# A change to a kernel

A Trainium2 kernel in raw Bass. Each change is traced through the code before it is run; then its result is given, and at the end why.

## The inputs

From the reference program:

~~~python
kernel_name = 'mk_conv_preact_d1_conv_nhwc768_r4_1a7e5a'
~~~

The reference program's inputs, by name, type and shape:

~~~text
x: float32 [2, 16, 32, 192]
L0_conv_wq: float32 [192, 192]
L0_conv_bq: float32 [192]
L0_conv_wk: float32 [192, 192]
L0_conv_bk: float32 [192]
L0_conv_wv: float32 [192, 192]
L0_conv_bv: float32 [192]
L0_conv_wo: float32 [192, 192]
L0_conv_bo: float32 [192]
L0_conv_attn_biases: float32 [12, 2]
L0_conv_ln1_g: float32 [192]
L0_conv_ln1_b: float32 [192]
L0_conv_ln3_g: float32 [192]
L0_conv_ln3_b: float32 [192]
L0_conv_w1: float32 [192, 768]
L0_conv_b1: float32 [768]
L0_conv_w2: float32 [768, 192]
L0_conv_b2: float32 [192]
~~~

## The kernel

This version passes the check below.

~~~python
import concourse.bass as bass
from concourse import mybir
from contextlib import ExitStack
fp32 = mybir.dt.float32
fp32r = mybir.dt.float32r
int32 = mybir.dt.int32
ALU = mybir.AluOpType
ACT = mybir.ActivationFunctionType
AX = mybir.AxisListType
P = 128
B, C, S, D = 2, 16, 32, 192
T = C * S
NT = T // P
NH, HD = 12, 16
F = 768
NF = F // P
GROUPS, GW = 32, D // 32
GJ = 4
NG = NH // GJ
EPS = 1e-5
KA, KB = P, D - P
DQK = 2 * D
ROW_BIAS, ROW_MAX, ROWS = 64, 98, 100
VW = 32
COL = {}
_at = 0
for _name, _n in (("ident", P), ("cos", NT * 4), ("sin", NT * 4), ("nsin", NT * 4), ("g1", 2), ("c1", 2), ("g3", 2), ("c3", 2), ("b1", NF), ("qscale", 1), ("low", 1), ("ca", 1), ("cb", 1), ("ab0", NH), ("ab1", NH)):
    COL[_name] = (_at, _at + _n)
    _at += _n
NSMALL = _at
NW = 3 * D + D + F
NWS = 3 * D + F
NROW = 3 * D + D + D
NPROB = 12
PER = GJ * NT
EXP_LAG = 24
PV_BANK, FILL_BANKS, EXP_BANKS, MAX_BANKS = 0, (1, 2), (3, 4), (5, 6, 7)
def schedule():
    head = [("sum", 0, 0), ("gn", 0, 0), ("centre", 0, 0), ("sum", 0, 1), ("gn", 0, 1), ("var", 0, 0), ("scale", 0, 0)]
    head += [("stats1", 0, t) for t in range(NT)] + [("wbias", 0, 0), ("wsplit", 0, 0), ("wbias", 0, 2)]
    head += [("z1", 0, t) for t in range(NT)] + [("norm1", 0, c) for c in range(2)]
    head += [("sum", 1, 0), ("low1", 0, 0), ("low1", 0, 1), ("wbias", 0, 1), ("gn", 1, 0), ("centre", 1, 0)]
    head += [("proj", 0, 0), ("proj", 0, 1), ("sum", 1, 1), ("proj", 0, 2), ("proj", 0, 3), ("gn", 1, 1)]
    head += [("tr_qk", 0, 0), ("tr_qk", 0, 1), ("var", 1, 0), ("tr_qk", 0, 2)]
    head += [("stack", 0, i) for i in range(4)]
    slots = {}
    def put(k, *steps):
        slots.setdefault(k, []).extend(steps)
    units = NH * NT
    for k in range(B * units):
        b, u = divmod(k, units)
        put(k, ("max", b, u))
        if u % PER == PER - 1:
            put(k, ("split", b, u // PER))
            put(k + 2, ("maxrow", b, u // PER))
        put(EXP_LAG + k, ("exp", b, u))
        put(EXP_LAG + k + 2, ("pv", b, u))
        if u % PER == PER - 1 and k < B * units - 1:
            put(EXP_LAG + k + 5, ("tr_o", b, u // PER))
    fill = [(1, ("stack", 0, 4)), (2, ("stack", 0, 5)), (3, ("stack", 0, 6)), (4, ("stack", 0, 7)),
            (3, ("proj", 0, NT)), (6, ("proj", 0, NT + 1)), (14, ("wsplit", 0, 1)), (0, ("scale", 1, 0)),
            (16, ("norm1", 1, 0)), (17, ("norm1", 1, 1)), (16, ("low1", 1, 0)), (17, ("low1", 1, 1)),
            (36, ("proj", 1, NT)), (39, ("proj", 1, NT + 1))]
    fill += [(7 + t, ("stats1", 1, t)) for t in range(NT)] + [(12 + t, ("z1", 1, t)) for t in range(NT)]
    fill += [(19 + 2 * n, ("proj", 1, n)) for n in range(NT)] + [(29 + 2 * n, ("tr_qk", 1, n)) for n in range(NG)]
    done = EXP_LAG + units
    fill += [(done + 16, ("tr_attn", 0, 0)), (done + 18, ("tr_attn", 0, 1)), (done + 21, ("out", 0, 0)),
             (done + 24, ("out", 0, 1)), (done + 38, ("norm3", 0, 0)), (done + 39, ("low3", 0, 0)),
             (done + 40, ("norm3", 0, 1)), (done + 41, ("low3", 0, 1))]
    fill += [(done + 26 + t, ("stats3", 0, t)) for t in range(NT)] + [(done + 32 + t, ("z3", 0, t)) for t in range(NT)]
    for k, step in fill:
        put(k, step)
    middle = sorted(((k, step) for k in slots for step in slots[k]), key=lambda at: at[0])
    up0, up1 = ([("up", b, n) for n in range(NF)] for b in range(B))
    tail = (up0[:2] + [("tr_o", B - 1, NG - 1)] + up0[2:3] + [("tr_attn", 1, c) for c in range(2)] + up0[3:5]
            + [("out", 1, n) for n in range(2)] + up0[5:] + [("stats3", 1, t) for t in range(NT)]
            + [("z3", 1, t) for t in range(NT)] + [("down", 0, n) for n in range(2)]
            + [("norm3", 1, 0), ("norm3", 1, 1), ("low3", 1, 0), ("low3", 1, 1)] + up1 + [("down", 1, n) for n in range(2)])
    return head, middle, tail
HEAD, SLOTS, TAIL = schedule()
MIDDLE = [step for _, step in SLOTS]
STEPS = HEAD + MIDDLE + TAIL
LATER = {"act": {"norm1": 1, "tr_qk": 1, "maxrow": 1, "pv": 1, "tr_attn": 1, "norm3": 1, "stack": 1},
         "dve": {"proj": 1, "tr_qk": 2, "low1": 2, "low3": 2, "tr_o": 2, "out": 2}}
def order(engine):
    return HEAD + [step for _, step in sorted(SLOTS, key=lambda at: at[0] + LATER[engine].get(at[1][0], 0))] + TAIL
GROUP_LIST = [(b, g) for b in range(B) for g in range(NG)]
FILLING = ("wbias", "gn", "norm1", "norm3", "proj", "tr_qk", "stack", "maxrow", "pv", "tr_o", "tr_attn", "out", "up", "down")
def banks():
    bank, turn, before, last = {}, {}, {}, {}
    for part in (HEAD, MIDDLE, TAIL):
        n = 0
        for step in part:
            kind, b, i = step
            if kind not in FILLING:
                continue
            if kind == "pv" and i % PER:
                for table in (bank, turn):
                    table[step] = table[(kind, b, i - 1)]
                continue
            if part is MIDDLE and kind == "pv":
                k = PV_BANK
            else:
                k = FILL_BANKS[n % 2] if part is MIDDLE else n % 8
                n += 1
            bank[step] = k
            before[step] = last.get(k)
            turn[step] = turn[last[k]] + 1 if k in last else 1
            last[k] = step
    return bank, turn, before
BANK, TURN, BEFORE = banks()
HEAD_LAST = {BANK[s]: s for s in HEAD if s in BANK}
LOAD_AFTER = {}
for _b, _h in ((_b, _h) for _b in range(B) for _h in range(NH) if _b or _h >= GJ):
    _need = [("tr_qk", _b, _h // GJ)]
    if _b:
        _need.append(("exp", 0, PER * (_h // GJ) + PER - GJ + _h % GJ))
    LOAD_AFTER.setdefault(max(_need, key=STEPS.index), []).append((_b, _h))
NTH = {}
for _s in STEPS:
    NTH[_s] = 1 + sum(1 for t in NTH if t[0] == _s[0])
for _s in STEPS:
    if _s[0] == "pv":
        NTH[_s] = NG * _s[1] + _s[2] // PER + 1
def build(nc, x, small, wa, wb, w2, rows, keyrows, out):
    ctx = ExitStack()
    with ctx:
        def sb(name, shape, dt=fp32):
            return ctx.enter_context(nc.sbuf_tensor(name, shape, dt))
        def sem(name):
            return ctx.enter_context(nc.semaphore(name))
        x_sb = sb("x_sb", [P, B, NT, D])
        y_sb = sb("y_sb", [P, B, NT, D])
        small_sb = sb("small_sb", [P, NSMALL])
        wa_sb = sb("wa_sb", [KA, NW])
        wb_sb = sb("wb_sb", [P, NW])
        wa_h = sb("wa_h", [KA, NWS], fp32r)
        wa_l = sb("wa_l", [KA, NWS], fp32r)
        wb_h = sb("wb_h", [P, NWS], fp32r)
        wb_l = sb("wb_l", [P, NWS], fp32r)
        w2_sb = sb("w2_sb", [P, NF, D])
        rows_sb = sb("rows_sb", [P, NROW])
        keyrows_sb = sb("keyrows_sb", [P, T])
        mean_w = sb("mean_w", [P, P])
        squares = sb("squares", [P, NT, D])
        y_out = squares
        sums = sb("sums", [P, GROUPS])
        z_sb = sb("z_sb", [P, NT, D])
        n1 = [sb(f"n1_{k}", [P, T], fp32r) for k in ("high", "low", "rest")]
        n3 = [sb(f"n3_{k}", [P, T], fp32r) for k in ("high", "low", "rest")]
        at_a, at_b = wa_sb[:, 0:T], wb_sb[0:KB, 0:T]
        qk_sb = sb("qk_sb", [P, NT, 2 * NH, HD])
        rot = sb("rot", [P, 2, 2, 2 * NH, 2, 4])
        v_sb = sb("v_sb", [P, B, NT, NH, VW])
        qk_h = sb("qk_h", [P, 3, T], fp32r)
        qk_l = sb("qk_l", [P, 3, T], fp32r)
        q_st = sb("q_st", [P, NH, T], fp32r)
        k_st = sb("k_st", [P, NH, T], fp32r)
        probs = sb("probs", [P, NPROB, T])
        negmax = sb("negmax", [P, NT, GJ])
        negmax_p = sb("negmax_p", [P, NT, 2, GJ])
        maxrow = sb("maxrow", [2 * GJ, T], fp32r)
        o_sb = keyrows_sb
        b1_sb = sb("b1_sb", [P, NF])
        sq = sb("sq", [P, GROUPS])
        rec = sb("rec", [P, NT, GJ])
        spare = qk_sb[:, :, :, :].rearrange("p t h d -> p (t h d)").rearrange("p (a t c) -> p a t c", a=2, t=NT)
        attn, flat = spare[:, 0], spare[:, 1]
        hid_sb = sb("hid_sb", [P, B, NF, T])
        sel = n3[0:2]
        stat_g = sb("stat_g", [P, 2, GROUPS])
        stat = sb("stat", [P, NT, 6])
        mv = sb("mv", [P, NT, 2])
        newton = sb("newton", [P, 2, GROUPS])
        rstd = sb("rstd", [P, NT])
        pool_v = sb("pool_v", [P, GROUPS])
        half = sb("half", [P, GROUPS])
        coef = sb("coef", [P, 4, NH])
        ps = [ctx.enter_context(nc.psum_tensor(f"bank{i}", [P, T], fp32))[:, :] for i in range(8)]
        scr = nc.dram_tensor("qk_scratch", (B, NG, 2 * GJ, 3 * HD, T), fp32, kind="Internal").ap()
        x_in = [sem(f"x_in{b}") for b in range(B)]
        small_in = sem("small_in")
        key_in = sem("key_in")
        w_in = sem("w_in")
        w2_in = sem("w2_in")
        rows_in = sem("rows_in")
        filled = [sem(f"filled{i}") for i in range(8)]
        const_ok = sem("const_ok")
        v_ones = sem("v_ones")
        centred = sem("centred")
        stats_ok = sem("stats_ok")
        rstd_ok = sem("rstd_ok")
        eps_ok = sem("eps_ok")
        squared = sem("squared")
        vars_ok = sem("vars_ok")
        gn_ok = sem("gn_ok")
        z_ok = sem("z_ok")
        n1h_ok = sem("n1h_ok")
        n1l_ok = sem("n1l_ok")
        n3h_ok = sem("n3h_ok")
        n3l_ok = sem("n3l_ok")
        at_ok = sem("at_ok")
        wh_ok = [sem(f"wh_ok{i}") for i in range(2)]
        wl_ok = [sem(f"wl_ok{i}") for i in range(2)]
        w_scaled = sem("w_scaled")
        wbias_ok = sem("wbias_ok")
        summed = sem("summed")
        std_ok = sem("std_ok")
        proj_ok = sem("proj_ok")
        rope_ok = [sem(f"rope_ok{t}") for t in range(NT)]
        h_ok = sem("h_ok")
        l_ok = sem("l_ok")
        scr_ok = [sem(f"scr_ok{c}") for c in range(3)]
        st_ok = [sem(f"st_ok{h}") for h in range(NH)]
        st_const = sem("st_const")
        st_bias = sem("st_bias")
        coef_ok = sem("coef_ok")
        max_filled = sem("max_filled")
        max_ok = sem("max_ok")
        split_ok = sem("split_ok")
        mrow_ok = sem("mrow_ok")
        st_max = [sem(f"st_max{g}") for g in range(NG)]
        exp_filled = sem("exp_filled")
        exp_ok = sem("exp_ok")
        o_ok = sem("o_ok")
        attn_ok = sem("attn_ok")
        flat_ok = sem("flat_ok")
        ybo_ok = sem("ybo_ok")
        xb2_ok = sem("xb2_ok")
        res_ok = sem("res_ok")
        hid_ok = sem("hid_ok")
        out_ok = sem("out_ok")
        stored = sem("stored")
        pool_v_ok = sem("pool_v_ok")
        rot_ok = [sem(f"rot_ok{e}") for e in range(2)]
        sel_ok = sem("sel_ok")
        stacked = sem("stacked")
        pv_used = sem("pv_used")
        dve_chain = sem("dve_chain")
        block = ctx.enter_context(nc.Block())
        read = {"wbias": wbias_ok, "norm1": n1l_ok, "tr_attn": at_ok, "norm3": n3l_ok, "proj": proj_ok, "tr_qk": l_ok, "stack": stacked,
                "maxrow": mrow_ok, "pv": o_ok, "tr_o": attn_ok, "out": flat_ok, "up": hid_ok, "down": out_ok}
        def wait_read(eng, step):
            kind, b, n = step
            if kind == "gn":
                eng.wait_ge((centred, vars_ok)[n], b + 1)
            else:
                eng.wait_ge(read[kind], NTH[step])
        def wait_filled(eng, step):
            eng.wait_ge(filled[BANK[step]], TURN[step])
        def col(name, rows_=slice(None)):
            return small_sb[rows_, COL[name][0]:COL[name][1]]
        def view(ap, *dims):
            return bass.AP(tensor=ap.tensor, offset=ap.offset, ap=[list(ap.ap[0]), *[list(d) for d in dims]])
        def work(step):
            return ps[BANK[step]]
        WRITES = 48
        ROPES = ([(0, 1), (0, 3)], [(0, 0), (0, 2)] + [(1, t) for t in range(NT)])
        def rope(eng, e, b, n):
            times = ROPES[e].index((b, n))
            before = ROPES[e][times - 1] if times else None
            eng.wait_ge(proj_ok, (NT + 2) * b + n + 1)
            low, high = qk_sb[:, n, :, 0:4], qk_sb[:, n, :, 8:12]
            both = view(qk_sb[:, n], [HD, 2 * NH], [HD // 2, 2], [1, 4])
            own, partner = rot[:, e, 0], rot[:, e, 1]
            at = slice(4 * n, 4 * n + 4)
            if before:
                eng.wait_ge(rope_ok[before[1]], before[0] + 1)
            eng.tensor_tensor(own, both, view(col("cos")[:, at], [0, 2 * NH], [0, 2], [1, 4]), ALU.mult)\
               .then_inc(rot_ok[e], 1)
            eng.tensor_tensor(partner[:, :, 0, :], high, view(col("nsin")[:, at], [0, 2 * NH], [1, 4]), ALU.mult)\
               .then_inc(rot_ok[e], 1)
            eng.tensor_tensor(partner[:, :, 1, :], low, view(col("sin")[:, at], [0, 2 * NH], [1, 4]), ALU.mult)\
               .then_inc(rot_ok[e], 1)
            eng.wait_ge(rot_ok[e], 3 * (times + 1))
            eng.tensor_tensor(both, own, partner, ALU.add).then_inc(rope_ok[n], 1)
        def wait_stacks(eng, b, h):
            if b == 0 and h < GJ:
                eng.wait_ge(stacked, 2 * (h + 1))
            else:
                eng.wait_ge(st_ok[h], 32 * (b + (h >= GJ)))
        def wait_pv(eng, i):
            g, u = divmod(i, PER)
            if u == PER - 1:
                wait_filled(eng, ("pv", g // NG, PER * (g % NG) + u))
            else:
                eng.wait_ge(pv_used, (PER - 1) * g + u + 1)
        PIECES = ((0, 3 * D, 0, col("g1")), (4 * D, 4 * D + F, 3 * D, col("g3")))
        def weights_low(eng, which):
            lo, hi, at, gain = PIECES[which]
            for w, high, dst, c in ((wa_sb, wa_h, wa_l, 0), (wb_sb, wb_h, wb_l, 1)):
                eng.wait_ge(wh_ok[which], c + 1)
                eng.scalar_tensor_tensor(out=dst[:, at:at + hi - lo], in0=w[:, lo:hi], scalar=gain[:, c:c + 1],
                                         in1=high[:, at:at + hi - lo].bitcast(fp32),
                                         op0=ALU.mult, op1=ALU.subtract).then_inc(wl_ok[which], 1)
        def scale(eng, b):
            eng.wait_ge(squared, b + 1)
            yv = view(y_sb[:, b], [D, NT], [GW, GROUPS], [1, GW])
            eng.tensor_tensor(yv, yv, view(stat_g[:, 1, :], [0, NT], [1, GROUPS], [0, GW]), ALU.mult)\
               .then_inc(gn_ok, 1)
        @block.sync
        def _(sp):
            tokens = "b (v c) s d -> b (c s) v d"
            xv, ov = x.rearrange(tokens, v=NT), out.rearrange(tokens, v=NT)
            sp.dma_start(x_sb[:, 0], xv[0]).then_inc(x_in[0], 16)
            sp.dma_start(wa_sb[:], wa).then_inc(w_in, 16)
            for half_ in range(2):
                sp.dma_start(wb_sb[KB * half_:KB * (half_ + 1), :], wb).then_inc(w_in, 16)
            sp.dma_start(rows_sb[:], rows.partition_broadcast(P)).then_inc(rows_in, 16)
            sp.dma_start(x_sb[:, 1], xv[1]).then_inc(x_in[1], 16)
            sp.dma_start(keyrows_sb[ROW_BIAS:ROWS, :], keyrows).then_inc(key_in, 16)
            sp.dma_start(w2_sb[:], w2).then_inc(w2_in, 16)
            sp.wait_ge(key_in, 16)
            sp.dma_start(k_st[ROW_BIAS:ROWS, :, :].bitcast(fp32),
                         view(keyrows_sb[ROW_BIAS:ROWS, :], [0, NH], [1, T])).then_inc(st_const, 16)
            def load_head(b, h):
                sp.wait_ge(scr_ok[h // GJ], WRITES * (b + (h >= GJ)))
                if b:
                    sp.wait_ge(exp_ok, PER * (h // GJ) + PER - GJ + h % GJ + 1)
                for st, at, step_, start in ((q_st, h % GJ, 0, 1), (k_st, GJ + h % GJ, 1, 0)):
                    src = scr[b, h // GJ, at, HD * start:HD * (start + 1), :]
                    src = bass.AP(tensor=src.tensor, offset=src.offset, ap=[[step_ * HD * T, 2], [T, 2 * HD], [1, T]])
                    sp.dma_start(st[0:ROW_BIAS, h, :].bitcast(fp32), src).then_inc(st_ok[h], 16)
            for step in STEPS:
                kind, b, n = step
                if kind == "tr_qk" and (b or n):
                    for src, ok, row, first in ((qk_h, h_ok, 1, 0), (qk_l, l_ok, 2, 0), (qk_l, l_ok, 0, GJ)):
                        sp.wait_ge(ok, NG * b + n + 1)
                        sp.dma_start(scr[b, n, first:, HD * row:HD * (row + 1), :],
                                     src[HD * first:P, n, :].bitcast(fp32)).then_inc(scr_ok[n], 16)
                for lb, lh in LOAD_AFTER.get(step, []):
                    load_head(lb, lh)
                if kind == "maxrow":
                    sp.wait_ge(mrow_ok, NG * b + n + 1)
                    for part in range(2):
                        dst = q_st[ROW_MAX + part:ROW_MAX + part + 1, GJ * n:GJ * (n + 1), :].bitcast(fp32)
                        sp.dma_start(dst, maxrow[GJ * part:GJ * (part + 1), :].bitcast(fp32)).then_inc(st_max[n], 16)
                if kind == "down":
                    sp.wait_ge(out_ok, 2 * b + n + 1)
                    sp.dma_start(ov[b][:, 2 * n:2 * n + 2], y_out[:, 2 * n:2 * n + 2, :]).then_inc(stored, 16)
            sp.wait_ge(stored, 16 * 2 * B)
        @block.gpsimd
        def _(pool):
            pool.memset(mean_w[:], 1.0 / (T * GW)).then_inc(const_ok, 1)
            pool.memset(v_sb[:], 1.0).then_inc(v_ones, 1)
            pool.memset(half[:], -0.5).then_inc(eps_ok, 1)
            pool.wait_ge(rows_in, 16)
            pool.wait_ge(eps_ok, 1)
            rstds = 0
            for part in range(2):
                pool.memset(sel[part][:].bitcast(fp32), 0.0).then_inc(sel_ok, 1)
            pool.wait_ge(sel_ok, 2)
            pool.wait_ge(small_in, 16)
            for part, k, first, apart, times in ((0, 0, 0, 2, 2), (1, 0, 1, 2, 2), (0, 1, 1, 1, 2), (1, 1, 0, 3, 2)):
                dst = view(sel[part][:, 64 * k + HD * first:], [2 * 64, GJ], [HD * apart, times], [1, HD])
                src = view(col("ident")[:, GJ * HD * k:], [HD, GJ], [0, times], [1, HD])
                pool.tensor_copy(dst, src).then_inc(sel_ok, 1)
            def rsqrt(dst, var, n):
                v = pool_v[:, 0:n]
                pool.tensor_scalar(v, var, EPS, None, ALU.add).then_inc(pool_v_ok, 1)
                pool.wait_ge(pool_v_ok, rstds + 1)
                pool.tensor_tensor(dst, v, half[:, 0:n], ALU.pow).then_inc(rstd_ok, 1)
                pool.wait_ge(rstd_ok, rstds + 1)
            for step in STEPS:
                kind, b, n = step
                if step == ("var", 1, 0):
                    pool.wait_ge(vars_ok, b + 1)
                    rsqrt(stat_g[:, 1, :], stat_g[:, 0, :], GROUPS)
                    rstds += 1
                if step == ("scale", 1, 0):
                    scale(pool, b)
                if step == ("wsplit", 0, 1):
                    lo, hi, at, gain = PIECES[1]
                    pool.wait_ge(wbias_ok, 3)
                    for c, (w, high, dst) in enumerate(((wa_sb, wa_h, wa_l), (wb_sb, wb_h, wb_l))):
                        pool.wait_ge(wh_ok[1], c + 1)
                        pool.tensor_scalar(w[:, lo:hi], w[:, lo:hi], gain[:, c:c + 1], None, ALU.mult)\
                            .then_inc(w_scaled, 1)
                        pool.wait_ge(w_scaled, c + 1)
                        pool.tensor_tensor(dst[:, at:at + hi - lo], w[:, lo:hi], high[:, at:at + hi - lo].bitcast(fp32),
                                           ALU.subtract).then_inc(wl_ok[1], 1)
                if kind == "proj" and (b, n) in ROPES[1]:
                    rope(pool, 1, b, n)
                if kind in ("stats1", "stats3") and n == NT - 1:
                    pool.wait_ge(stats_ok, b + 1 + (B if kind == "stats3" else 0))
                    rsqrt(rstd[:], mv[:, :, 1], NT)
                    rstds += 1
                if step in (("norm1", 1, 1), ("tr_qk", 1, NG - 1)):
                    b = int(kind == "tr_qk")
                    pool.wait_ge(centred, b + 1)
                    b2r = view(rows_sb[:, NROW - D:NROW], [0, NT], [1, D])
                    pool.tensor_tensor(x_sb[:, b], x_sb[:, b], b2r, ALU.add).then_inc(xb2_ok, 1)
                    pool.wait_ge(z_ok, NT * (b + 1))
                    bor = view(rows_sb[:, 3 * D:4 * D], [0, NT], [1, D])
                    pool.tensor_tensor(y_sb[:, b], y_sb[:, b], bor, ALU.add).then_inc(ybo_ok, 1)
                if kind == "z3" and n == 0:
                    pool.wait_ge(flat_ok, 2 * b + 2)
                    pool.wait_ge(xb2_ok, b + 1)
                    pool.tensor_tensor(x_sb[:, b], flat, x_sb[:, b], ALU.add).then_inc(res_ok, 1)
        @block.scalar
        def _(act):
            act.dma_start(small_sb[:], small).then_inc(small_in, 16)
            def weights_high(which):
                act.wait_ge(small_in, 16)
                lo, hi, at, gain = PIECES[which]
                for w, dst, c in ((wa_sb, wa_h, 0), (wb_sb, wb_h, 1)):
                    act.activation(dst[:, at:at + hi - lo], w[:, lo:hi], ACT.Copy, scale=gain[:, c:c + 1])\
                       .then_inc(wh_ok[which], 1)
            act.wait_ge(const_ok, 1)
            act.activation(sq[:, 0:1], mean_w[:, 0:1], ACT.Sqrt).then_inc(std_ok, 1)
            exps = 0
            for step in order("act"):
                kind, b, n = step
                if kind == "centre":
                    act.wait_ge(centred, b + 1)
                    if b:
                        act.wait_ge(summed, 2)
                    act.activation(squares[:], y_sb[:, b], ACT.Square).then_inc(squared, 1)
                if step == ("var", 0, 0):
                    act.wait_ge(vars_ok, 1)
                    act.wait_ge(std_ok, 1)
                    act.activation(sq[:], newton[:, 0, :], ACT.Sqrt).then_inc(std_ok, 1)
                    act.wait_ge(w_in, 48)
                    weights_high(0)
                bias_heads = range(GJ) if step == ("wbias", 0, 2) else range(GJ + 2 * n, GJ + 2 * n + 2) if kind == "proj" and b == 0 and n < NT else ()
                if bias_heads:
                    act.wait_ge(coef_ok, 1)
                    act.wait_ge(key_in, 16)
                    for h in bias_heads:
                        act.activation(q_st[ROW_BIAS:ROW_MAX, h, :], keyrows_sb[ROW_BIAS:ROW_MAX, :], ACT.Copy,
                                       scale=coef[ROW_BIAS:ROW_MAX, 3, h:h + 1]).then_inc(st_bias, 1)
                if step == ("wsplit", 0, 1):
                    weights_high(1)
                if kind in ("norm1", "norm3"):
                    wait_filled(act, step)
                    if b:
                        wait_filled(act, ("proj", 0, NT + 1) if kind == "norm1" else ("up", 0, NF - 1))
                    elif kind == "norm3":
                        wait_filled(act, ("stack", 0, 2 * GJ - 1))
                    m, dst = ((KA, (n1, n3)[kind == "norm3"][0]), (KB, (n1, n3)[kind == "norm3"][2]))[n]
                    act.activation(dst[0:m, :], work(step)[0:m, :], ACT.Copy)\
                       .then_inc(n1h_ok if kind == "norm1" else n3h_ok, 1)
                if kind == "tr_qk":
                    wait_filled(act, step)
                    if b and n:
                        act.wait_ge(scr_ok[n], WRITES)
                    elif b:
                        wait_filled(act, ("stack", 0, 2 * GJ - 1))
                    act.activation(qk_h[:, n, :], work(step), ACT.Copy, scale=col("qscale")).then_inc(h_ok, 1)
                if kind == "stack":
                    wait_filled(act, step)
                    act.activation((q_st, k_st)[n % 2][0:ROW_BIAS, n // 2, :], work(step)[0:ROW_BIAS, :], ACT.Copy)\
                       .then_inc(stacked, 1)
                if kind == "maxrow":
                    wait_filled(act, step)
                    if NTH[step] > 1:
                        pb, pg = GROUP_LIST[NTH[step] - 2]
                        act.wait_ge(st_max[pg], 32 * (pb + 1))
                    act.activation(maxrow[:], work(step)[0:2 * GJ, :], ACT.Copy).then_inc(mrow_ok, 1)
                if kind == "exp":
                    if exps >= NPROB:
                        wait_pv(act, exps - NPROB)
                    act.wait_ge(exp_filled, exps + 1)
                    act.activation(probs[:, exps % NPROB, :], ps[EXP_BANKS[exps % len(EXP_BANKS)]], ACT.Exp).then_inc(exp_ok, 1)
                    exps += 1
                if kind == "pv" and n % PER == PER - 1:
                    wait_filled(act, step)
                    if NTH[step] > 1:
                        wait_filled(act, ("tr_o", *GROUP_LIST[NTH[step] - 2]))
                    act.wait_ge(st_const, 16)
                    act.activation(o_sb[:], work(step), ACT.Copy).then_inc(o_ok, 1)
                if kind == "tr_attn":
                    wait_filled(act, step)
                    if b:
                        wait_filled(act, ("out", 0, 1))
                    m, dst = ((KA, at_a), (KB, at_b))[n]
                    act.wait_ge(wl_ok[0], 2)
                    act.wait_ge(wbias_ok, 2)
                    act.activation(dst, work(step)[0:m, :], ACT.Copy).then_inc(at_ok, 1)
                if kind == "up":
                    wait_filled(act, step)
                    act.wait_ge(wbias_ok, 3)
                    act.activation(hid_sb[:, b, n, :], work(step), ACT.Gelu, bias=b1_sb[:, n:n + 1]).then_inc(hid_ok, 1)
        @block.tensor
        def _(pe):
            ident = col("ident")
            def turn(step, src, m, ok=None, count=0):
                for t in range(NT):
                    if ok is rope_ok:
                        pe.wait_ge(rope_ok[t], count + 1)
                    elif ok is not None:
                        pe.wait_ge(ok, count + t + 1)
                    mm = pe.transpose(work(step)[0:m, P * t:P * (t + 1)], src(t), ident)
                return mm
            def contract(dst, left, right):
                pairs = ((0, 0), (0, 1), (1, 0), (2, 2), (2, 3))
                for k, (i, j) in enumerate(pairs):
                    mm = pe.matmul(dst, left(i), right(j), start=(k == 0), stop=(k == len(pairs) - 1))
                return mm
            def weights(lo, hi):
                return lambda j: (wa_h, wa_l, wb_h, wb_l)[j][:, lo:hi]
            def tile(t):
                return slice(P * t, P * (t + 1))
            pe.wait_ge(const_ok, 1)
            maxs = exps = 0
            for step in STEPS:
                kind, b, n = step
                if kind in FILLING:
                    if BEFORE.get(step):
                        wait_read(pe, BEFORE[step])
                    if step in TAIL and BANK[step] in EXP_BANKS + MAX_BANKS:
                        pe.wait_ge(exp_ok if BANK[step] in EXP_BANKS else max_ok, NT * NH * B)
                    w = work(step)
                if kind == "wbias":
                    pe.wait_ge(small_in, 16)
                    pe.wait_ge(w_in, 48)
                    parts = ((0, wa_sb, KA), (1, wb_sb, KB))
                    lo, hi = ((0, DQK), (DQK, 3 * D), (0, 0))[n]
                    for c, wt, m in parts if n < 2 else ():
                        mm = pe.matmul(w[:, 0:hi - lo], view(col("c1", slice(0, m))[:, c:c + 1], [0, P]),
                                       wt[0:m, lo:hi], start=(c == 0), stop=(c == 1))
                    for j in range(NF if n == 2 else 0):
                        for c, wt, m in parts:
                            mm = pe.matmul(w[:, j:j + 1], wt[0:m, 4 * D + P * j:4 * D + P * (j + 1)],
                                           col("c3", slice(0, m))[:, c:c + 1], start=(c == 0), stop=(c == 1))
                if kind == "gn":
                    pe.wait_ge(summed, 2 * b + n + 1)
                    mm = pe.matmul(w[:, 0:GROUPS], mean_w[:], sums[:], start=True, stop=True)
                if kind in ("norm1", "norm3"):
                    if n == 0:
                        pe.wait_ge(small_in, 16)
                    lo, hi = ((0, KA), (KA, D))[n]
                    mm = turn(step, lambda t: z_sb[:, t, lo:hi], hi - lo, z_ok, NT * (b + (B if kind == "norm3" else 0)))
                if kind == "proj":
                    pe.wait_ge(n1h_ok, 2 * b + 2)
                    pe.wait_ge(n1l_ok, 2 * b + 2)
                    pe.wait_ge(wh_ok[0], 2)
                    pe.wait_ge(wl_ok[0], 2)
                    if n < NT:
                        mm = contract(w[:, 0:DQK], lambda i: n1[i][:, tile(n)], weights(0, DQK))
                    else:
                        for k in range(2):
                            mm = contract(w[:, D * k:D * (k + 1)], lambda i: n1[i][:, tile(2 * (n - NT) + k)],
                                          weights(DQK, 3 * D))
                if kind == "stack":
                    pe.wait_ge(sel_ok, 6)
                    pe.wait_ge(l_ok, 1)
                    for part, src in enumerate((qk_h, qk_l)):
                        mm = pe.matmul(w[0:ROW_BIAS, :], sel[part][:, 64 * n:64 * (n + 1)], src[:, 0, :],
                                       start=(part == 0), stop=(part == 1))
                if kind == "tr_qk":
                    mm = turn(step, lambda t: view(qk_sb[:, t, 2 * GJ * n, :], [1, P]), P, rope_ok, b)
                if kind == "maxrow":
                    pe.wait_ge(split_ok, NTH[step])
                    mm = turn(step, lambda t: negmax_p[:, t].rearrange("p a j -> p (a j)"), 2 * GJ)
                if kind == "max":
                    h, t = divmod(n, NT)
                    wait_stacks(pe, b, h)
                    pe.wait_ge(st_const, 16)
                    pe.wait_ge(st_bias, h + 1)
                    bank = MAX_BANKS[maxs % len(MAX_BANKS)]
                    if maxs >= len(MAX_BANKS):
                        pe.wait_ge(max_ok, maxs + 1 - len(MAX_BANKS))
                    elif bank in HEAD_LAST:
                        wait_read(pe, HEAD_LAST[bank])
                    pe.matmul(ps[bank], q_st[0:ROW_MAX, h, tile(t)], k_st[0:ROW_MAX, h, :],
                              start=True, stop=True).then_inc(max_filled, 1)
                    maxs += 1
                if kind == "exp":
                    t, h = n % PER // GJ, n // PER * GJ + n % GJ
                    pe.wait_ge(st_max[h // GJ], 32 * (b + 1))
                    bank = EXP_BANKS[exps % len(EXP_BANKS)]
                    if exps >= len(EXP_BANKS):
                        pe.wait_ge(exp_ok, exps + 1 - len(EXP_BANKS))
                    elif bank in HEAD_LAST:
                        wait_read(pe, HEAD_LAST[bank])
                    pe.matmul(ps[bank], k_st[0:ROWS, h, tile(t)], q_st[0:ROWS, h, :],
                              start=True, stop=True).then_inc(exp_filled, 1)
                    exps += 1
                if kind == "pv":
                    t, j = divmod(n % PER, GJ)
                    i = NH * NT * b + n
                    if n % PER == 0:
                        pe.wait_ge(proj_ok, (NT + 2) * (b + 1))
                    pe.wait_ge(exp_ok, i + 1)
                    mm = pe.matmul(w[VW * j:VW * (j + 1), :], v_sb[:, b, t, n // PER * GJ + j, :], probs[:, i % NPROB, :],
                                   start=(t == 0), stop=(t == NT - 1), tile_position=(0, VW * j))
                if kind == "tr_o":
                    pe.wait_ge(o_ok, NTH[step])
                    mm = turn(step, lambda t: o_sb[:, tile(t)], P)
                if kind == "tr_attn":
                    pe.wait_ge(attn_ok, NG * (b + 1))
                    lo, hi = ((0, KA), (KA, D))[n]
                    mm = turn(step, lambda t: attn[:, t, lo:hi], hi - lo)
                if kind == "out":
                    pe.wait_ge(at_ok, 2 * (b + 1))
                    for k in range(2):
                        pe.matmul(w[:, D * k:D * (k + 1)], at_a[:, tile(2 * n + k)], wa_sb[:, 3 * D:4 * D],
                                  start=True, stop=False)
                        mm = pe.matmul(w[:, D * k:D * (k + 1)], at_b[:, tile(2 * n + k)], wb_sb[0:KB, 3 * D:4 * D],
                                       start=False, stop=True)
                if kind == "up":
                    pe.wait_ge(n3h_ok, 2 * (b + 1))
                    pe.wait_ge(n3l_ok, 2 * (b + 1))
                    pe.wait_ge(wh_ok[1], 2)
                    pe.wait_ge(wl_ok[1], 2)
                    lo = 3 * D + P * n
                    pairs = ((0, 0), (1, 0), (0, 1), (2, 2), (3, 2))
                    for k, (i, j) in enumerate(pairs):
                        mm = pe.matmul(w, weights(lo, lo + P)(i), n3[j][:], start=(k == 0), stop=(k == len(pairs) - 1))
                if kind == "down":
                    pe.wait_ge(w2_in, 16)
                    pe.wait_ge(hid_ok, NF * (b + 1))
                    for k in range(2):
                        for f in range(NF):
                            mm = pe.matmul(w[:, D * k:D * (k + 1)], hid_sb[:, b, f, tile(2 * n + k)], w2_sb[:, f, :],
                                           start=(f == 0), stop=(f == NF - 1))
                if kind == "pv" and n % PER < PER - 1:
                    mm.then_inc(pv_used, 1)
                elif kind in FILLING:
                    mm.then_inc(filled[BANK[step]], 1)
        @block.vector
        def _(dve):
            links = [0]
            def link(ins):
                links[0] += 1
                ins.then_inc(dve_chain, 1)
                dve.wait_ge(dve_chain, links[0])
            def sum_groups(src, count):
                dve.wait_ge(*count)
                dve.tensor_reduce(sums[:], view(src, [GW, GROUPS], [D, NT], [1, GW]), AX.XY, ALU.add).then_inc(summed, 1)
            def stats(src, t):
                dve.bn_stats(stat[:, t, :], src[:, t, :]).then_inc(dve_chain, 1)
                links[0] += 1
                if t == NT - 1:
                    dve.wait_ge(dve_chain, links[0])
                    for k in range(NT):
                        dve.bn_aggr(mv[:, k, :], stat[:, k, :])\
                           .then_inc(*((stats_ok, 1) if k == NT - 1 else (dve_chain, 1)))
                    links[0] += NT - 1
            def normed(src, t, count):
                dve.wait_ge(rstd_ok, count)
                dve.tensor_scalar(z_sb[:, t, :], src[:, t, :], mv[:, t, 0:1], rstd[:, t:t + 1],
                                  ALU.subtract, ALU.mult).then_inc(z_ok, 1)
            def coefficients():
                dve.wait_ge(small_in, 16)
                r = slice(ROW_BIAS, ROW_MAX)
                link(dve.tensor_scalar(coef[r, 0, :], col("ab0", r), col("ca", r), None, ALU.mult))
                link(dve.scalar_tensor_tensor(out=coef[r, 1, :], in0=col("ab1", r), scalar=col("cb", r),
                                              in1=coef[r, 0, :], op0=ALU.mult, op1=ALU.add))
                link(dve.tensor_copy(coef[r, 2, :].bitcast(fp32r), coef[r, 1, :]))
                link(dve.tensor_scalar(coef[r, 0, :], coef[r, 2, :], col("low", r), None, ALU.mult))
                dve.tensor_tensor(coef[r, 3, :], coef[r, 1, :], coef[r, 0, :], ALU.subtract).then_inc(coef_ok, 1)
            maxs = 0
            for step in order("dve"):
                kind, b, n = step
                if kind == "sum" and n == 0:
                    if b:
                        wait_filled(dve, ("gn", 0, 1))
                    sum_groups(x_sb[:, b], (x_in[b], 16))
                if kind == "centre":
                    wait_filled(dve, ("gn", b, 0))
                    dve.tensor_tensor(y_sb[:, b], view(x_sb[:, b], [D, NT], [GW, GROUPS], [1, GW]),
                                      view(work(("gn", b, 0)), [0, NT], [1, GROUPS], [0, GW]), ALU.subtract)\
                       .then_inc(centred, 1)
                    if b == 0:
                        coefficients()
                if kind == "sum" and n == 1:
                    wait_filled(dve, ("gn", b, 0))
                    sum_groups(squares[:], (squared, b + 1))
                if kind == "var":
                    var_step = ("gn", b, 1)
                    wait_filled(dve, var_step)
                    if b:
                        dve.tensor_copy(stat_g[:, 0, :], work(var_step)[:, 0:GROUPS]).then_inc(vars_ok, 1)
                    else:
                        v, t, r = newton[:, 0, :], newton[:, 1, :], stat_g[:, 1, :]
                        dve.tensor_scalar(v, work(var_step)[:, 0:GROUPS], EPS, None, ALU.add).then_inc(vars_ok, 1)
                        dve.wait_ge(std_ok, 2)
                        link(dve.reciprocal(r, sq[:]))
                        link(dve.tensor_tensor(t, r, r, ALU.mult))
                        dve.wait_ge(vars_ok, 1)
                        link(dve.scalar_tensor_tensor(out=t, in0=t, scalar=-0.5, in1=v, op0=ALU.mult, op1=ALU.mult))
                        link(dve.scalar_tensor_tensor(out=r, in0=t, scalar=1.5, in1=r, op0=ALU.add, op1=ALU.mult))
                if step == ("scale", 0, 0):
                    scale(dve, b)
                if kind == "stats1":
                    dve.wait_ge(gn_ok, b + 1)
                    stats(y_sb[:, b], n)
                if kind == "wbias" and n == 0:
                    dve.wait_ge(rows_in, 16)
                    wait_filled(dve, step)
                    dve.tensor_tensor(rows_sb[:, 0:DQK], rows_sb[:, 0:DQK], work(step)[:, 0:DQK], ALU.add)\
                       .then_inc(wbias_ok, 1)
                if kind == "wbias" and n == 2:
                    wait_filled(dve, step)
                    dve.tensor_tensor(b1_sb[:], col("b1"), work(step)[:, 0:NF], ALU.add).then_inc(wbias_ok, 1)
                if kind == "wbias" and n == 1:
                    wait_filled(dve, step)
                    dve.tensor_tensor(rows_sb[:, DQK:3 * D], rows_sb[:, DQK:3 * D], work(step)[:, 0:D], ALU.add)\
                       .then_inc(wbias_ok, 1)
                if step == ("wsplit", 0, 0):
                    weights_low(dve, 0)
                if kind in ("low1", "low3"):
                    full = work((kind.replace("low", "norm"), b, n))
                    dve.wait_ge(n1h_ok if kind == "low1" else n3h_ok, 2 * b + n + 1)
                    dst = n1 if kind == "low1" else n3
                    if n == 0:
                        ins = dve.tensor_tensor(dst[1][:], full, dst[0][:].bitcast(fp32), ALU.subtract)
                    else:
                        ins = dve.tensor_tensor(dst[2][KB:P, :], full[0:KB, :], dst[2][0:KB, :].bitcast(fp32),
                                                ALU.subtract)
                    ins.then_inc(n1l_ok if kind == "low1" else n3l_ok, 1)
                if kind == "z1":
                    if b:
                        wait_filled(dve, ("norm1", 0, 1))
                    normed(y_sb[:, b], n, 1 + 2 * b)
                if kind == "stats3":
                    dve.wait_ge(flat_ok, 2 * b + 2)
                    stats(flat, n)
                if kind == "z3":
                    wait_filled(dve, ("norm1", 1, 1) if b == 0 else ("norm3", 0, 1))
                    normed(flat, n, 4 + b)
                if kind == "proj":
                    wait_filled(dve, step)
                    dve.wait_ge(wbias_ok, 1)
                    if n < NT:
                        if b:
                            wait_filled(dve, ("tr_qk", b - 1, 2))
                        dve.tensor_tensor(qk_sb[:, n].rearrange("p h d -> p (h d)"), work(step)[:, 0:DQK],
                                          rows_sb[:, 0:DQK], ALU.add).then_inc(proj_ok, 1)
                        if (b, n) in ROPES[0]:
                            rope(dve, 0, b, n)
                    else:
                        dve.wait_ge(v_ones, 1)
                        dve.wait_ge(wbias_ok, 2)
                        t = 2 * (n - NT)
                        dve.tensor_tensor(v_sb[:, b, t:t + 2, :, 0:HD], view(work(step), [D, 2], [HD, NH], [1, HD]),
                                          view(rows_sb[:, DQK:3 * D], [0, 2], [HD, NH], [1, HD]), ALU.add)\
                           .then_inc(proj_ok, 1)
                if kind == "tr_qk":
                    dve.wait_ge(h_ok, NG * b + n + 1)
                    if b and n:
                        dve.wait_ge(scr_ok[n], WRITES)
                    elif b:
                        wait_filled(dve, ("stack", 0, 2 * GJ - 1))
                    dve.scalar_tensor_tensor(out=qk_l[:, n, :], in0=work(step), scalar=col("qscale"),
                                             in1=qk_h[:, n, :].bitcast(fp32), op0=ALU.mult, op1=ALU.subtract)\
                       .then_inc(l_ok, 1)
                if kind == "max":
                    h, t = divmod(n, NT)
                    if n % (GJ * NT) == 0 and maxs:
                        dve.wait_ge(split_ok, NG * b + h // GJ)
                    maxs += 1
                    dve.wait_ge(max_filled, maxs)
                    dve.tensor_reduce(negmax[:, t, h % GJ:h % GJ + 1], ps[MAX_BANKS[(maxs - 1) % len(MAX_BANKS)]], AX.X, ALU.max,
                                      negate=True).then_inc(max_ok, 1)
                if kind == "split":
                    dve.wait_ge(max_ok, maxs)
                    if NTH[step] > 1:
                        wait_filled(dve, ("maxrow", *GROUP_LIST[NTH[step] - 2]))
                    link(dve.tensor_copy(negmax_p[:, :, 0, :].bitcast(fp32r), negmax[:]))
                    dve.tensor_tensor(negmax_p[:, :, 1, :], negmax[:], negmax_p[:, :, 0, :], ALU.subtract)\
                       .then_inc(split_ok, 1)
                if kind == "tr_o":
                    wait_filled(dve, step)
                    if n == 0:
                        wait_filled(dve, ("tr_attn", 0, 1) if b else ("tr_qk", 1, NG - 1))
                    link(dve.reciprocal(rec[:], view(work(step)[:, HD:HD + 1], [P, NT], [VW, GJ])))
                    dve.tensor_tensor(view(attn[:, :, 64 * n:64 * (n + 1)], [D, NT], [HD, GJ], [1, HD]),
                                      view(work(step), [P, NT], [VW, GJ], [1, HD]),
                                      view(rec[:], [GJ, NT], [1, GJ], [0, HD]), ALU.mult).then_inc(attn_ok, 1)
                if kind == "out":
                    wait_filled(dve, step)
                    dve.wait_ge(ybo_ok, b + 1)
                    if b and n == 0:
                        dve.wait_ge(res_ok, b)
                    dve.tensor_tensor(flat[:, 2 * n:2 * n + 2, :], view(work(step), [D, 2], [1, D]),
                                      y_sb[:, b, 2 * n:2 * n + 2, :], ALU.add).then_inc(flat_ok, 1)
                if kind == "down":
                    wait_filled(dve, step)
                    dve.wait_ge(res_ok, b + 1)
                    if b:
                        dve.wait_ge(stored, 16 * 2 * b)
                    dve.tensor_tensor(y_out[:, 2 * n:2 * n + 2, :], view(work(step), [D, 2], [1, D]),
                                      x_sb[:, b, 2 * n:2 * n + 2, :], ALU.add).then_inc(out_ok, 1)
def kernel(**inputs):
    import numpy as np
    import concourse.bacc as bacc
    from concourse.bass_utils import run_bass_kernel_spmd as run
    p = {k.removeprefix("L0_conv_"): np.asarray(v) for k, v in inputs.items()}
    f = np.float32
    def chunks(v):
        a = np.zeros((P, 2), f)
        a[:, 0] = v[:KA]
        a[:, 1] = np.tile(v[KA:], 2)
        return a
    fraction = f(2.0) * np.arange(4, dtype=f) / f(HD)
    angles = np.arange(T, dtype=f)[:, None] / (f(10000.0) ** fraction).astype(f)[None, :]
    table = {"cos": np.cos(angles), "sin": np.sin(angles), "nsin": -np.sin(angles)}
    table = {k: v.astype(f).reshape(NT, P, 4).transpose(1, 0, 2).reshape(P, NT * 4) for k, v in table.items()}
    row = np.arange(P)
    low = ((row >= ROW_BIAS + C) & (row < ROW_BIAS + 2 * C)) | (row == ROW_BIAS + 2 * C + 1)
    is_b1 = row >= ROW_BIAS + 2 * C
    small = np.concatenate([
        np.eye(P, dtype=f), table["cos"], table["sin"], table["nsin"], chunks(p["ln1_g"]), chunks(p["ln1_b"]),
        chunks(p["ln3_g"]), chunks(p["ln3_b"]), p["b1"].reshape(NF, P).T,
        np.where(row < GJ * HD, f(HD ** -0.5), f(1))[:, None], low.astype(f)[:, None],
        np.where(is_b1, 0, 1).astype(f)[:, None], np.where(is_b1, 1, -1).astype(f)[:, None],
        np.broadcast_to(p["attn_biases"][:, 0], (P, NH)), np.broadcast_to(p["attn_biases"][:, 1], (P, NH))], axis=1)
    def turns(q, k):
        both = np.stack([a.reshape(-1, NG, GJ * HD) for a in (q, k)], axis=2)
        return both.reshape(*q.shape[:-1], 2 * D)
    w = np.concatenate([turns(p["wq"], p["wk"]), p["wv"], p["wo"], p["w1"]], axis=1)
    onehot = (np.arange(C)[:, None] == np.arange(T)[None, :] // S).astype(f)
    arrays = {
        "x": p["x"], "small": small, "wa": w[:KA], "wb": w[KA:],
        "w2": p["w2"].reshape(NF, P, D).transpose(1, 0, 2),
        "rows": np.concatenate([turns(p["bq"], p["bk"]), p["bv"], p["bo"], p["b2"]]),
        "keyrows": np.concatenate([onehot, onehot, np.ones((ROWS - ROW_BIAS - 2 * C, T), f)]),
    }
    nc = bacc.Bacc("TRN2", target_bir_lowering=False, num_devices=1)
    arrays = {f"in_{k}": np.ascontiguousarray(v) for k, v in arrays.items()}
    args = [nc.dram_tensor(k, v.shape, fp32, kind="ExternalInput").ap() for k, v in arrays.items()]
    out = nc.dram_tensor("out_0", (B, C, S, D), fp32, kind="ExternalOutput").ap()
    build(nc, *args, out)
    return run(nc, [arrays], core_ids=[0]).results[0]["out_0"]
~~~

## The check

Each version is built for the chip and then run in the instruction-level simulator with its race detector on. The run must end, and the outputs must be finite and agree with the reference within bounds. A version can fail by a data race, a semaphore race, a deadlock, NaN or inf, wrong values, a read of memory that it has not written, or a refusal by the build. The simulator fills memory that was never written with NaN and refuses most reads of bytes that still belong to an earlier tile.

## Change 1, to the kernel above

~~~diff
--- before.py
+++ after.py
@@ -34,7 +34,7 @@
 NPROB = 12
 PER = GJ * NT
 EXP_LAG = 24
-PV_BANK, FILL_BANKS, EXP_BANKS, MAX_BANKS = 0, (1, 2), (3, 4), (5, 6, 7)
+WORK_BANKS, EXP_BANKS, MAX_BANKS = (0, 1), (2, 3, 4), (5, 6, 7)
 def schedule():
     head = [("sum", 0, 0), ("gn", 0, 0), ("centre", 0, 0), ("sum", 0, 1), ("gn", 0, 1), ("var", 0, 0), ("scale", 0, 0)]
     head += [("stats1", 0, t) for t in range(NT)] + [("wbias", 0, 0), ("wsplit", 0, 0), ("wbias", 0, 2)]
@@ -54,7 +54,8 @@
             put(k, ("split", b, u // PER))
             put(k + 2, ("maxrow", b, u // PER))
         put(EXP_LAG + k, ("exp", b, u))
-        put(EXP_LAG + k + 2, ("pv", b, u))
+        if u % GJ == GJ - 1:
+            put(EXP_LAG + k + 2, *(("pv", b, u - GJ + 1 + j) for j in range(GJ)))
         if u % PER == PER - 1 and k < B * units - 1:
             put(EXP_LAG + k + 5, ("tr_o", b, u // PER))
     fill = [(1, ("stack", 0, 4)), (2, ("stack", 0, 5)), (3, ("stack", 0, 6)), (4, ("stack", 0, 7)),
@@ -87,29 +88,40 @@
 GROUP_LIST = [(b, g) for b in range(B) for g in range(NG)]
 FILLING = ("wbias", "gn", "norm1", "norm3", "proj", "tr_qk", "stack", "maxrow", "pv", "tr_o", "tr_attn", "out", "up", "down")
 def banks():
-    bank, turn, before, last = {}, {}, {}, {}
-    for part in (HEAD, MIDDLE, TAIL):
-        n = 0
-        for step in part:
-            kind, b, i = step
-            if kind not in FILLING:
-                continue
-            if kind == "pv" and i % PER:
-                for table in (bank, turn):
-                    table[step] = table[(kind, b, i - 1)]
-                continue
-            if part is MIDDLE and kind == "pv":
-                k = PV_BANK
-            else:
-                k = FILL_BANKS[n % 2] if part is MIDDLE else n % 8
-                n += 1
-            bank[step] = k
-            before[step] = last.get(k)
-            turn[step] = turn[last[k]] + 1 if k in last else 1
-            last[k] = step
-    return bank, turn, before
-BANK, TURN, BEFORE = banks()
-HEAD_LAST = {BANK[s]: s for s in HEAD if s in BANK}
+    bank, turn, before, last, given = {}, {}, {}, {}, {}
+    free, n = tuple(range(8)), 0
+    after_max = STEPS.index(("max", B - 1, NH * NT - 1))
+    for at, step in enumerate(STEPS):
+        kind, b, i = step
+        if step == MIDDLE[0]:
+            free = WORK_BANKS + EXP_BANKS
+            given |= {k: last.get(k) for k in MAX_BANKS}
+        elif step == ("exp", 0, 0):
+            free = WORK_BANKS[1:]
+            given |= {k: last.get(k) for k in EXP_BANKS}
+        elif at == after_max + 1:
+            free = free + MAX_BANKS
+        elif step == TAIL[0]:
+            free = tuple(range(8))
+        if kind not in FILLING:
+            continue
+        if kind == "pv" and i % PER:
+            for table in (bank, turn):
+                table[step] = table[(kind, b, i - 1)]
+            continue
+        if kind == "pv":
+            group = NG * b + i // PER
+            k = WORK_BANKS[group % 2]
+            free = WORK_BANKS[(group + 1) % 2:][:1] + tuple(f for f in free if f not in WORK_BANKS)
+        else:
+            k = free[n % len(free)]
+            n += 1
+        bank[step] = k
+        before[step] = last.get(k)
+        turn[step] = turn[last[k]] + 1 if k in last else 1
+        last[k] = step
+    return bank, turn, before, given, set(STEPS[after_max:])
+BANK, TURN, BEFORE, GIVEN, AFTER_MAX = banks()
 LOAD_AFTER = {}
 for _b, _h in ((_b, _h) for _b in range(B) for _h in range(NH) if _b or _h >= GJ):
     _need = [("tr_qk", _b, _h // GJ)]
@@ -508,7 +520,7 @@
                 if kind in FILLING:
                     if BEFORE.get(step):
                         wait_read(pe, BEFORE[step])
-                    if step in TAIL and BANK[step] in EXP_BANKS + MAX_BANKS:
+                    if step in AFTER_MAX and BANK[step] in EXP_BANKS + MAX_BANKS:
                         pe.wait_ge(exp_ok if BANK[step] in EXP_BANKS else max_ok, NT * NH * B)
                     w = work(step)
                 if kind == "wbias":
@@ -561,8 +573,8 @@
                     bank = MAX_BANKS[maxs % len(MAX_BANKS)]
                     if maxs >= len(MAX_BANKS):
                         pe.wait_ge(max_ok, maxs + 1 - len(MAX_BANKS))
-                    elif bank in HEAD_LAST:
-                        wait_read(pe, HEAD_LAST[bank])
+                    elif GIVEN[bank]:
+                        wait_read(pe, GIVEN[bank])
                     pe.matmul(ps[bank], q_st[0:ROW_MAX, h, tile(t)], k_st[0:ROW_MAX, h, :],
                               start=True, stop=True).then_inc(max_filled, 1)
                     maxs += 1
@@ -572,8 +584,8 @@
                     bank = EXP_BANKS[exps % len(EXP_BANKS)]
                     if exps >= len(EXP_BANKS):
                         pe.wait_ge(exp_ok, exps + 1 - len(EXP_BANKS))
-                    elif bank in HEAD_LAST:
-                        wait_read(pe, HEAD_LAST[bank])
+                    elif GIVEN[bank]:
+                        wait_read(pe, GIVEN[bank])
                     pe.matmul(ps[bank], k_st[0:ROWS, h, tile(t)], q_st[0:ROWS, h, :],
                               start=True, stop=True).then_inc(exp_filled, 1)
                     exps += 1
~~~

### Trace

1. The diff, hunk by hunk.
   - Constants: `PV_BANK`, `FILL_BANKS` go; `WORK_BANKS` = (0, 1), `EXP_BANKS` = (2, 3, 4), `MAX_BANKS` = (5, 6, 7).
   - `schedule()`: four `pv` steps of one t are put together at slot `EXP_LAG + k + 2`, when u % 4 == 3.
   - `banks()`: one running n, a `free` list that changes at `MIDDLE[0]`, `("exp", 0, 0)`, the last max and `TAIL[0]`. pv groups alternate banks 0 and 1, and fillers take the other one. It touches BANK, TURN, BEFORE and `filled[...]`, and adds GIVEN and AFTER_MAX.
   - PE filler wait: the exp/max drain wait now covers AFTER_MAX.
   - PE `max` and `exp`: first use of a bank waits on `GIVEN[bank]` instead of HEAD_LAST.

2. Constants. `EXP_BANKS` now has three entries. PE waits `exp_ok >= exps + 1 - 3`, ACT reads `EXP_BANKS[exps % len(EXP_BANKS)]`, and both use the length. PE exp 3 waits exp_ok 1, which is the read of exp 0 in bank 2. No stale name remains: `PV_BANK` and `FILL_BANKS` were used only in the replaced `banks()`. Closed.

3. pv batching against `probs`. ACT exp i waits `wait_pv(act, i - 12)`. pv 0..3 sit at slot 24+3+2 = 29, where iteration order places them ahead of exp 5 (put into slot 29 at iteration 5). ACT exp 12 needs `pv_used >= 1`, which PE gives at slot 29, before PE exp 12 at slot 36. For i = 27, pv 15 is the last of its group, and `wait_filled` on pv 15 (slot 41) precedes PE exp 27 (slot 51). pv indices still rise 0, 1, 2, ..., so `(PER - 1) * g + u + 1` counts correctly. `start=(t == 0)` is issued for four j in succession on different 32-partition quadrants, which the Trainium skill (PSUM) calls independent. Closed.

4. First use of exp and max banks. `GIVEN` records max banks at `MIDDLE[0]`, after all HEAD fills. It records exp banks at `("exp", 0, 0)`, slot 24, after fills such as `("proj", 1, 2)` of slot 23. Could PE exp wait on a DVE step that itself waits on a later max? proj of slot 23 has DVE key 24 and comes from an earlier slot, so it stands before max 24. It needs only max 23, issued by PE before slot 24. Closed.

5. Filler banks from slot 24. `free = WORK_BANKS[1:]` = (1,). The first pv (group 0, slot 29) takes bank 0 and computes `free` = `WORK_BANKS[1:][:1]` + () = (1,). So every filler of slots 24 to 43 uses bank 1: proj(1,3) slot 25, tr_qk(1,0) 29, tr_qk(1,1) 31, maxrow and tr_qk(1,2) 33, proj(1,4) 36, proj(1,5) 39.
   Does the tight reuse at slot 33 close a cycle? maxrow waits the DVE read of tr_qk(1,1), key 31+2 = 33. It comes from slot 31, hence ahead of max 33 on DVE, and needs max 32 only, which PE issued earlier. tr_qk(1,2) then waits `mrow_ok`, ACT key 34, after exp of slot 33. PE issued that exp earlier in slot 33. Neither closes a cycle.

6. tr_o of group 0. It is put at slot 24+15+5 = 44, and `free` is (1,), so BANK = 1. The first pv of group 1 (u = 16) comes with k = 19 at slot 24+19+2 = 45. `group` = 1, so k = `WORK_BANKS[1 % 2]` = 1. Is anything filled on bank 1 between them? maxrow slots are 17, 33, 49, and fill entries between 40 and 87 do not exist (done = 72, earliest done+16 = 88). So nothing intervenes, and `BEFORE[("pv", 0, 16)]` = `("tr_o", 0, 0)`. PE therefore executes `wait_read`, i.e. `attn_ok >= 1`, before pv 16.

7. Who gives `attn_ok` 1, and what must DVE do first? `LATER["dve"]["tr_o"]` is 2, so DVE's key is 46. The sort is stable, so tr_o (slot 44) stands before max of slot 46 but after max of slot 45, whose key is 45. For that max, `maxs` becomes 46 and DVE runs `dve.wait_ge(max_filled, maxs)`, i.e. max_filled >= 46.

8. Where does PE issue the 46th max? Inside slot 45 the list order is the order of `put`: iteration 19 put the pv batch, iteration 21 put exp 21, iteration 45 put max 45. PE follows STEPS unshifted, so its stream is: tr_o(0,0), exp 20, max 44 (slot 44), then pv 16 with its wait, pv 17..19, exp 21, max 45. At pv 16, `max_filled` can reach only 45.

9. The cycle. PE is held at pv 16 on `attn_ok >= 1`. DVE is held at max 45 on `max_filled >= 46`, with tr_o(0,0) behind it in program order. A wait in an engine's stream stops what follows it; the PSUM page calls the VectorE queue strict FIFO and says that MATMULs start in program order. Nothing else increments `max_filled`, and only DVE's tr_o increments `attn_ok`. No timing avoids this.
   In the code before the change, pv 16 waited in bank 0 on `o_ok`, an ACT increment, and tr_o's bank was not needed by a pv, so this edge is new.

10. Does anything fail before slot 45? tr_o's own inputs close: pv 12..15 at slot 41 fill bank 0, ACT copies `o_sb` at key 42, and PE tr_o waits `o_ok >= 1`. ACT needs `st_const` and the filled pv only. DVE tr_o's guard on `("tr_qk", 1, NG - 1)` was filled at slot 33. Each bank handed over earlier is gated by BEFORE or GIVEN, so no unordered PSUM access shows before the stop.

11. Remaining hunk. AFTER_MAX starts at the last max, and fillers given exp or max banks wait the full 96 counts there. After that max no exp bank is in `free` until the tail, where all exps have already been issued. This part closes, though it is never reached.

12. Forecast: the stop in steps 6 to 9 is certain on every schedule and comes first. PE at pv 16 and DVE at max 45 wait on each other for ever.

Verdict before the run: it deadlocks (chance of passing: 3 in 100).

### Result

The version deadlocked.

~~~text
DeadlockException: Deadlock detected!
simulate(): machine quiescent with 9 timeline(s) still parked — deadlock:
  Core 0: PE waits for DVE, DVE waits for PE.
  Core 0: PE is stuck at I-1408 (EventSemaphore, just before kernel.py:598): attn_ok (Sem173) is 0 and must be >= 1. DVE I-2688 (TensorTensor, kernel.py:782) would add 1, but comes 3 instructions after I-2683, where DVE is stuck; 5 more instructions would add to it.
  Core 0: DVE is stuck at I-2683 (TensorReduce, kernel.py:768): max_filled (Sem163) is 45 and must be >= 46. PE I-1423 (Matmult, kernel.py:578) would add 1, but comes 9 instructions after I-1408, where PE is stuck; 50 more instructions would add to it.
  Core 0: SP is stuck at I-139 (DMACopy, kernel.py:349): mrow_ok (Sem166) is 2 and must be >= 3. ACT I-456 (Activation, kernel.py:471) would add 1, but comes 10 instructions after I-441, where ACT is stuck; 3 more instructions would add to it.
  Core 0: PL is stuck at I-282 (TensorScalarPtr, kernel.py:372): stats_ok (Sem118) is 2 and must be >= 3. DVE I-2843 (BNStatsAggregate, kernel.py:650) would add 1, but comes 87 instructions after I-2683, where DVE is stuck; 1 more instruction would add to it.
  Core 0: ACT is stuck at I-441 (Activation, kernel.py:476): exp_filled (Sem170) is 21 and must be >= 22. PE I-1418 (Matmult, kernel.py:589) would add 1, but comes 6 instructions af
~~~

## Trying a fix

Steps 6 to 9 found it: PE stands at `attn_ok` 0 of 1, DVE at `max_filled` 45 of 46. DVE's `tr_o` must precede the max of the next slot. Lag 1 does that for every group and keeps the alternating banks.

~~~diff
--- before.py
+++ after.py
@@ -83,5 +83,5 @@
 STEPS = HEAD + MIDDLE + TAIL
 LATER = {"act": {"norm1": 1, "tr_qk": 1, "maxrow": 1, "pv": 1, "tr_attn": 1, "norm3": 1, "stack": 1},
-         "dve": {"proj": 1, "tr_qk": 2, "low1": 2, "low3": 2, "tr_o": 2, "out": 2}}
+         "dve": {"proj": 1, "tr_qk": 2, "low1": 2, "low3": 2, "tr_o": 1, "out": 2}}
 def order(engine):
     return HEAD + [step for _, step in sorted(SLOTS, key=lambda at: at[0] + LATER[engine].get(at[1][0], 0))] + TAIL
~~~

`tr_o` of slot 44 gets DVE key 45 and, by the stable sort, precedes max 45; it needs only max 44, which PE issues before pv 16. Slots 60, 76 and 92 close alike; the `tr_o` of slot 108 lies in bank 7. Its earlier place still follows the `tr_qk` and `tr_attn` fills it waits for. The risk is a hidden fault after slot 45, chiefly where max banks pass to fillers, but those wait for `max_ok` 96. Chance of passing: 90 in 100.

The patched version passed the check.

The run confirms the shorter lag under the check; the patched version was not run on a chip. It cures the fault: both waits stay, and `tr_o` gives up one slot in which DVE could take a max first. "must precede the max" is too strong: putting max 45, 61, 77 and 93 each ahead of the `pv` batch of its slot would also break the cycle (not run). "every group" holds for groups 0 to 3, which alone have a next max. No hunk was tested alone.

## Why change 1 failed

The deciding rule, borne out by the messages, is that each engine runs its stream in program order through these waits. In the kernel first shown, `PV_BANK` kept `pv` out of the filler banks, so `pv` 16 waited for ACT's `o_ok`. A chip would hang too (not run); the Trainium skill's page on hangs lists an unsatisfiable set of semaphore waits as a cause.

The trace in hindsight. The forecast of the trace was right, and steps 6 to 9 decided it and hold. ACT's `exp_filled` of 21 against 22 also fits step 8, where exp 21 follows the blocked `pv` 16. The run reached this point, which settles for this run that nothing stopped it earlier (steps 5 and 10). Step 11 concerns code beyond the stop: the failing run does not test it, while the patched version keeps those lines and passed. No step rested on left-out lines.

To carry over. When a change makes one engine wait for another engine's increment, check that nothing ahead of that increment in the other engine's order waits for work that the first engine issues only after its new wait. Here a delay of two slots met a reuse after one.
